# A change to a kernel

A Trainium2 kernel in raw Bass. Each change is traced through the code before it is run; then its result is given, and at the end why.

## The inputs

From the reference program:

~~~python
kernel_name = 'mk_sandwich_d1_jaxref_r4_3895c6'
_drawn_inputs = setup_inputs
def setup_inputs(seed: int=0):
    np.random.seed(seed)
    _w = jnp.asarray
    def _L0_attn_setup():
        import jax, jax.numpy as jnp
        import numpy as np
        import math
        B, S, D = (4, 512, 256)
        H = 16
        HD = D // H
        DL = 64
        LAMBDA_DECAY = 0.01
        key = jax.random.key(seed)
        ks = jax.random.split(key, 8)
        sc = lambda fan_in: 1.0 / math.sqrt(fan_in)
        return {'x': jax.random.normal(ks[0], (B, S, D), dtype=jnp.float32), 'W_q': jax.random.normal(ks[1], (D, D), dtype=jnp.float32) * sc(D), 'W_k': jax.random.normal(ks[2], (D, D), dtype=jnp.float32) * sc(D), 'W_v': jax.random.normal(ks[3], (D, D), dtype=jnp.float32) * sc(D), 'W_o': jax.random.normal(ks[4], (D, D), dtype=jnp.float32) * sc(D), 'W_down_kv': jax.random.normal(ks[5], (D, DL), dtype=jnp.float32) * sc(D), 'W_up_k': jax.random.normal(ks[6], (DL, D), dtype=jnp.float32) * sc(DL), 'W_up_v': jax.random.normal(ks[7], (DL, D), dtype=jnp.float32) * sc(DL)}
    _L0_attn_in = _L0_attn_setup()
    def _L0_ffn_setup():
        import jax, jax.numpy as jnp
        import numpy as np
        HIDDEN = 256
        N_ROUTED = 16
        N_SHARED = 2
        TOP_K = 2
        MID_R = HIDDEN // 4
        MID_S = HIDDEN // 2
        key = jax.random.key(seed)
        ks = jax.random.split(key, 8)
        s = 0.02
        return {'x': jax.random.normal(ks[0], (2, 256, HIDDEN), dtype=jnp.float32), 'router_w': jax.random.normal(ks[1], (HIDDEN, N_ROUTED), dtype=jnp.float32) * s, 'wg_r': jax.random.normal(ks[2], (N_ROUTED, HIDDEN, MID_R), dtype=jnp.float32) * s, 'wu_r': jax.random.normal(ks[3], (N_ROUTED, HIDDEN, MID_R), dtype=jnp.float32) * s, 'wd_r': jax.random.normal(ks[4], (N_ROUTED, MID_R, HIDDEN), dtype=jnp.float32) * s, 'wg_s': jax.random.normal(ks[5], (N_SHARED, HIDDEN, MID_S), dtype=jnp.float32) * s, 'wu_s': jax.random.normal(ks[6], (N_SHARED, HIDDEN, MID_S), dtype=jnp.float32) * s, 'wd_s': jax.random.normal(ks[7], (N_SHARED, MID_S, HIDDEN), dtype=jnp.float32) * s}
    _L0_ffn_in = _L0_ffn_setup()
    _d = {'L0_attn_x': _L0_attn_in['x'], 'L0_attn_W_q': _L0_attn_in['W_q'], 'L0_attn_W_k': _L0_attn_in['W_k'], 'L0_attn_W_v': _L0_attn_in['W_v'], 'L0_attn_W_o': _L0_attn_in['W_o'], 'L0_attn_W_down_kv': _L0_attn_in['W_down_kv'], 'L0_attn_W_up_k': _L0_attn_in['W_up_k'], 'L0_attn_W_up_v': _L0_attn_in['W_up_v'], 'L0_ffn_router_w': _L0_ffn_in['router_w'], 'L0_ffn_wg_r': _L0_ffn_in['wg_r'], 'L0_ffn_wu_r': _L0_ffn_in['wu_r'], 'L0_ffn_wd_r': _L0_ffn_in['wd_r'], 'L0_ffn_wg_s': _L0_ffn_in['wg_s'], 'L0_ffn_wu_s': _L0_ffn_in['wu_s'], 'L0_ffn_wd_s': _L0_ffn_in['wd_s']}
    _x0 = _d['L0_attn_x']
    _d['L0_attn_x'] = jax.random.normal(jax.random.fold_in(jax.random.key(seed), 1), (2, 2048, 256), dtype=_x0.dtype)
    del _x0
    return _d
def setup_inputs(seed=0):
    import zlib
    import numpy as np
    out = dict(_drawn_inputs(seed))
    spreads = {}
    factors = {}
    for name, (base, spread) in spreads.items():
        noise = np.random.default_rng([zlib.crc32(name.encode()), seed]).standard_normal(out[name].shape)
        drawn = base * np.exp(spread * noise) if base else spread * noise
        out[name] = jnp.asarray(drawn.astype(out[name].dtype))
    for name, factor in factors.items():
        out[name] = (out[name] * factor).astype(out[name].dtype)
    return out
~~~

## The kernel

This version passes the check below. Parts that the changes do not touch are left out, as marked.

~~~python
import numpy as np
import concourse.bass as bass
from concourse import mybir
from contextlib import ExitStack
F32 = mybir.dt.float32
U32 = mybir.dt.uint32
I32 = mybir.dt.int32
BF16 = mybir.dt.bfloat16
ALU = mybir.AluOpType
ACT = mybir.ActivationFunctionType
AX = mybir.AxisListType
P = 128
B, S, D = 2, 2048, 256
T = B * S
H, HD = 16, 16
LAT = 64
DECAY = 0.01
KD = D // P
STRIP = 32
KT = S // P
CH = 512
QC = S // CH
CT = CH // P
NB = T // CH
NE, MR = 16, 64
NSH, MS = 2, 128
HT = (NSH * MS + NE * MR) // P
EPT = P // MR
LN_EPS = 1e-5
TOP_EPS = 1e-9
SAFE = 60.0
PRIME = 2
def emit(nc, io):
    ctx = ExitStack()
    with ctx:
        sb = lambda n, s, d=F32: ctx.enter_context(nc.sbuf_tensor(n, s, d))
        sem = lambda n: ctx.enter_context(nc.semaphore(n))
        ident = sb("ident", [P, P])
        small = sb("small", [P, 1152])
        xT = sb("xT", [P, KD, T])
        V_all = sb("V_all", [P, B * H, KT, HD])
        decay = sb("decay", [P, 2, S])
        w_qk = sb("w_qk", [P, 2, KD, D])
        w_unit = sb("w_unit", [P, 2, KD, P])
        stack = sb("stack", [P, 2, 4, S], BF16)
        part = sb("part", [P, 2, 2, 3, CH], BF16)
        work = sb("work", [P, 13312])
        ps = ctx.enter_context(nc.psum_tensor("ps", [P, 8, CH], F32))
        dram = lambda n, s: nc.dram_tensor(n, s, F32, kind="Internal").ap()
        attn_dram = dram("attn_dram", [T, D])
        parts_dram = nc.dram_tensor("parts_dram", [4, 3, B * H, HD, S], BF16, kind="Internal").ap()
# ... lines 52 to 58 left out
def carve(t, at, *shape):
    n = int(np.prod(shape))
    v = t[:, at:at + n]
    names = "abcd"[:len(shape)]
    if len(shape) > 1:
        v = v.rearrange(f"p ({' '.join(names)}) -> p {' '.join(names)}", **{k: s for k, s in zip(names[1:], shape[1:])})
    return v
def prologue(nc, io, sem, ident, xT, V_all, decay, small, w_qk, work, ps, **_):
# ... lines 67 to 77 left out
    xn = carve(work, 8192, 2, CT, D)
    bn = carve(small, 0, NB, CT, 6)
    mv = carve(small, 192, NB, CT, 2)
    ve = carve(small, 256, NB, CT)
    rs = carve(small, 288, NB, CT)
    mhalf = carve(small, 320, CT)
    ident_in, w_in, dec_in = sem("ident_in"), sem("w_in"), sem("dec_in")
    dec_ones = sem("dec_ones")
    x_in = [sem(f"x_in{i}") for i in range(4)]
    kv_sum, kvT_ps, kvT_sb = sem("kv_sum"), sem("kvT_ps"), sem("kvT_sb")
    cT_ps, cT_sb, eff_ps, eff_sb = sem("cT_ps"), sem("cT_sb"), sem("eff_ps"), sem("eff_sb")
    stats, aggr, var_eps, rstd, xn_ready = sem("stats"), sem("aggr"), sem("var_eps"), sem("rstd"), sem("xn_ready")
    half_set, xT_ps, xT_sb, v_ps, v_sb = sem("half_set"), sem("xT_ps"), sem("xT_sb"), sem("v_ps"), sem("v_sb")
    x_dram = io["L0_attn_x"].rearrange("b s d -> (b s) d").rearrange("(n j p) d -> n p j d", j=CT, p=P)
    rows = lambda w: w.rearrange("(k p) n -> p k n", p=P)
    with nc.Block() as block:
        @block.sync
        def _(sp):
# ... lines 96 to 110 left out
        def _(pool):
# ... lines 112 to 117 left out
        def _(dve):
# ... lines 119 to 148 left out
        def _(pe):
# ... lines 150 to 164 left out
            for n in range(NB):
# ... lines 166 to 175 left out
                for j in range(CT):
                    if j % 2 == 0 and n >= 1:
                        pe.wait_ge(v_sb, 2 * (n - 1) + j // 2 + 1)
                    for k in range(KD):
                        at = (n * CT + j) * P
# ... lines 181 to 185 left out
        def _(act):
# ... lines 187 to 200 left out
def attention(nc, io, sb, sem, ident, xT, V_all, decay, small, w_qk, w_unit, stack, part, work, ps, attn_dram, parts_dram, **_):
# ... lines 202 to 206 left out
    split = carve(work, 12288, 2, CH)
# ... lines 208 to 225 left out
    s_ = {n: sem("a_" + n) for n in names}
    s_.update(att_out=sem("a_att_out"), stk0=sem("a_stk0"), stk1=sem("a_stk1"), out0=sem("a_out0"), out1=sem("a_out1"))
    cst_in, vg_set, stack_set, mneg_set = sem("cst_in"), sem("vg_set"), sem("stack_set"), sem("mneg_set")
    wait = lambda eng, name, v: eng.wait_ge(s_[name], v + PRIME)
    prime = lambda eng, *ns: [eng.sem_inc(s_[n], PRIME) for n in ns]
# ... lines 231 to 234 left out
    PPU = P // HD // 2
    ROWS = 6 * HD
# ... lines 237 to 274 left out
    with nc.Block() as block:
        @block.sync
        def _(sp):
            sp.dma_start(dmask, io["c_diag"][0]).then_inc(cst_in, 16)
            sp.dma_start(dmaskT, io["c_diag"][1]).then_inc(cst_in, 16)
            def load_stack(m, par):
                for kind in range(4):
                    for row, pt in enumerate((0, 0, 0, 1, 1, 2) if kind in (QL, QU) else (0, 1, 2, 0, 1, 0)):
                        src = parts_dram[kind, pt, bass.ds(m, 1)].rearrange("o d s -> (o d) s")
                        sp.dma_start(stack[row * HD:(row + 1) * HD, par, kind, :], src).then_inc(s_[f"stk{par}"], 16)
            def store_parts(unit, c, which, k):
                wait(sp, "prep_sb", k + 1)
                for a in range(2):
                    kind = 2 * which + a
                    dst = parts_dram[kind].rearrange("i h d s -> i (h d) s")
                    dst = dst[:, bass.ds(unit * P, P), bass.ds(c * CH, CH)].rearrange("i r s -> r i s")
                    sp.dma_start(dst, part[:, which, a]).then_inc(s_[f"out{which}"], 16)
            def store_att(it):
                wait(sp, "att_sb", 2 * it + 2)
                dst = attn_dram.rearrange("(b t p) (u d) -> b u p t d", b=B, p=P, d=2 * HD)
                sp.dma_start(dst[bass.ds(it // (H // 2), 1), bass.ds(it % (H // 2), 1)].rearrange("b u p t d -> p (b u t) d"), att).then_inc(s_["att_out"], 16)
            def shift_rows(m, par):
                wait(sp, "mx_link", 4 * (m + 1))
                for q in (QL, QU):
                    for i in range(3):
                        dst = stack[ROWS + i:ROWS + i + 1, par, q, :].rearrange("a (t p) -> a t p", p=P)
# ... lines 301 to 330 left out
        def _(pool):
# ... lines 332 to 346 left out
            def place_diagonal(n, par, kt):
# ... lines 348 to 350 left out
                at = slice(kt * P, (kt + 1) * P)
# ... lines 352 to 370 left out
        def _(dve):
            prime(dve, *"proj_free prep_link prep_sb o_sb rden_sb att_sb d_sb mx_mul mx_red mx_all mx_neg mx_link mx_part z_add bd bd_link flag".split())
            def prepare(c, which, k, bank):
                at = slice(c * CH, (c + 1) * CH) if isinstance(c, int) else bass.ds(c * CH, CH)
# ... lines 375 to 390 left out
            def set_flag(slot):
# ... lines 392 to 394 left out
                at = flags[:, slot:slot + 1] if isinstance(slot, int) else flags[:, bass.ds(slot, 1)]
                nc.vector.tensor_scalar(at, bound_new[:, 0:1], SAFE, None, ALU.is_gt).then_inc(s_["flag"], 1)
            def normalise(m, par):
# ... lines 398 to 405 left out
                dst = att[:, :, par * HD:(par + 1) * HD].rearrange("p (c j) d -> p j c d", c=QC)
# ... lines 407 to 416 left out
            def maxima(m, par, bank):
# ... lines 418 to 428 left out
                nc.vector.tensor_scalar(mneg[:, 0:KT], mneg[:, 0:KT], -1.0, None, ALU.mult).then_inc(s_["mx_neg"], 1)
# ... lines 430 to 437 left out
                nc.vector.tensor_tensor(mleft[0:KT], mrow[0:KT], mrow3[0:KT, 0], ALU.subtract).then_inc(s_["mx_link"], 1)
# ... lines 439 to 441 left out
                nc.vector.tensor_tensor(mrow3[0:KT, 2], mleft[0:KT], mrow3[0:KT, 1], ALU.subtract).then_inc(s_["mx_link"], 1)
                for c in range(QC):
                    wait(dve, "z_ps", m * QC + c + 1)
                    nc.vector.tensor_tensor(diag_s[:, par, chunk(c)], diag_s[:, par, chunk(c)], ps[:, bank], ALU.add).then_inc(s_["z_add"], 1)
            for par in range(2):
                nc.vector.memset(stack[ROWS:P, par, QL:QU + 1, :], 0.0).then_inc(stack_set, 1)
                nc.vector.memset(stack[ROWS:P, par, KL:KU + 1, :], 1.0).then_inc(stack_set, 1)
# ... lines 449 to 456 left out
            dve.sem_inc(s_["bd"], 1)
# ... lines 458 to 461 left out
            def pair(it, prep, first, last):
                for par in range(2):
# ... lines 464 to 470 left out
                    if par == 0:
                        wait(dve, "prep_sb", 2 * QC + 2 * it + 2 if prep else 2 * QC + 2 * (NPAIR - PPU))
                        dve.sem_inc(s_["bd"], 1)
# ... lines 474 to 481 left out
        def _(pe):
            prime(pe, *"proj_ps sc_ps pv_done oT_ps d_ps mx_ps mxT_ps z_ps".split())
            def project(at, which, bank):
                for k in range(KD):
                    m = nc.tensor.matmul(ps[:, bank], w_unit[:, which, k], xT[:, k, at:at + CH] if isinstance(at, int) else xT[:, k, bass.ds(at, CH)],
                                         start=k == 0, stop=k == KD - 1)
                m.then_inc(s_["proj_ps"], 1)
# ... lines 489 to 507 left out
            def diagonal(m, par, c, bank):
                for j in range(CT):
                    at = (c * CT + j) * P
# ... lines 511 to 513 left out
            def maxima(m, par, bank):
# ... lines 515 to 526 left out
                nc.tensor.transpose(ps[:, bank, 0:P], mneg, ident[:, :]).then_inc(s_["mxT_ps"], 1)
                wait(pe, "mx_link", 4 * m + 1)
                wait(pe, "mx_rows", (m + 1) * (6 * 16))
                for c in range(QC):
                    if c:
                        wait(pe, "z_add", m * QC + c)
                    nc.tensor.matmul(ps[:, bank], stack[ROWS:ROWS + 3, par, KL, 0:P], stack[ROWS:ROWS + 3, par, QL, chunk(c)],
                                     start=True, stop=True).then_inc(s_["z_ps"], 1)
            wait(pe, "w", 1)
            for k in range(2 * QC):
                if k:
                    wait(pe, "proj_free", k)
                project(k // 2 * CH, k % 2, ACC + 1)
# ... lines 540 to 549 left out
            def pair(it, prep, first, last):
                for par in range(2):
                    n = it * 2 + par
                    idle = ACC + 1 - par
                    end = last and par
                    wait(pe, "vg", n + 1)
                    for s in range(NSTEP):
# ... lines 557 to 559 left out
                        elif not (first and par == 0):
                            products(1 - par, n - 1, NSTEP - 2 + s)
                        scores(par, n, s, 1)
                        if s == 2 and not (first and par == 0):
                            transposes(n - 1, 1 - par)
                        if par == 0 and prep:
                            at = ((it // PPU + 1) // KD) * S + (it % PPU) * CH
                            if s == 5:
                                wait(pe, "w", it + 2)
                                if not first:
                                    wait(pe, "att_sb", n)
                                project(at, 0, idle)
                            if s == 8:
                                wait(pe, "proj_free", 2 * QC + 2 * it + 1)
                                project(at, 1, idle)
                        if s >= NSTEP - QC - 1 and s < NSTEP - 1 and not end:
# ... lines 576 to 578 left out
                            else:
# ... lines 580 to 582 left out
                                elif not (first and par == 0):
# ... lines 584 to 587 left out
                        guarded(pe, it + par, lambda: maxima(n + 1, 1 - par, idle), counts)
            pairs(pe, pair)
            for s in (NSTEP - 2, NSTEP - 1):
                products(1, B * H - 1, s)
            transposes(B * H - 1, 1)
        @block.scalar
        def _(act):
            prime(act, "exp_done", "dexp")
            def pair(it, prep, first, last):
                for par in range(2):
                    n = it * 2 + par
                    wait(act, "d_sb", (n + 1) * QC)
                    wait(act, "z_add", (n + 1) * QC)
                    nc.scalar.activation(diag_s[:, par], diag_s[:, par], ACT.Exp, scale=SCALE).then_inc(s_["dexp"], 1)
                    for s in range(NSTEP):
                        for half in range(2):
                            wait(act, "sc_ps", n * NHALF + 2 * s + half + 1)
                            if half == 0:
                                wait(act, "pv_done", buffer_used(par, n, s))
                            src = ps[:, half_of(s, half):half_of(s, half) + 2].rearrange("p a b -> p (a b)")
                            a, z = half * HALF, (half + 1) * HALF
                            own = s * P
                            parts = [(a, z)] if not a <= own < z else [x for x in ((a, own), (own + P, z)) if x[0] < x[1]]
                            for lo, hi in parts:
# ... lines 612 to 842 stand in the diff
    NR = HT - NSH
    def loop(eng, body):
        with eng.Fori(0, NB // 2) as i:
            for par in range(2):
                body(i * 2 + par, par, i)
# ... lines 848 to 854 stand in the diff
            loop(sp, body)
            for par in range(2):
                sp.wait_ge(out_done[par], 16 * NB // 2 + PRIME)
        @block.gpsimd
        def _(pool):
            for par in range(2):
                pool.sem_inc(out_done[par], PRIME)
            nc.gpsimd.memset(mhalf, -0.5).then_inc(half3, 1)
            pool.wait_ge(half3, 1)
            def body(n, par, i):
                pool.wait_ge(fve, n + 1)
                nc.gpsimd.tensor_tensor(rs, ve, mhalf, ALU.pow).then_inc(frs, 1)
            loop(pool, body)
        @block.scalar
        def _(act):
            act.sem_inc(gate_sb, PRIME)
            def body(n, par, i):
                for h in range(HT):
                    act.wait_ge(g_ps, n * HT + h + 1)
                    if h >= 2:
                        act.wait_ge(hu_sb, n * HT + h - 1 + PRIME)
                    else:
                        act.wait_ge(hu_sb, n * HT + PRIME)
                    nc.scalar.activation(gate[:, h % 2], ps[:, h % 2], ACT.Silu).then_inc(gate_sb, 1)
            loop(act, body)
# ... lines 880 to 886 stand in the diff
                    if h >= 2:
                        pe.wait_ge(gate_sb, n * HT + h - 1 + PRIME)
                    else:
                        pe.wait_ge(gate_sb, n * HT + PRIME)
                    for k in range(KD):
                        m = nc.tensor.matmul(ps[:, h % 2], w_up[:, 0, k, h], x(k), start=k == 0, stop=k == KD - 1)
                    m.then_inc(g_ps, 1)
                    if h >= 2:
                        pe.wait_ge(hu_sb, n * HT + h - 1 + PRIME)
                    else:
                        pe.wait_ge(hu_sb, n * HT + PRIME)
                    if h >= NSH:
                        pe.wait_ge(h_sb, n * NR + max(h - NSH - 1, 0) + PRIME)
                    for k in range(KD):
                        m = nc.tensor.matmul(ps[:, 2 + h % 2], w_up[:, 1, k, h], x(k), start=k == 0, stop=k == KD - 1)
                    m.then_inc(u_ps, 1)
                    if h >= NSH:
                        e = h - NSH
                        nc.tensor.matmul(ps[:, 4 + h % 2], sel[:, e], combT[:, bass.ds(n * CH, CH)], start=True, stop=True).then_inc(c_ps, 1)
                pe.wait_ge(h_sb, (n + 1) * NR + PRIME)
                pe.wait_ge(hu_sb, (n + 1) * HT + PRIME)
                pe.wait_ge(fzn, n + PRIME)
                for j in range(CT):
                    for h in range(HT):
                        m = nc.tensor.matmul(ps[:, 6 + j // 2, (j % 2) * D:(j % 2 + 1) * D], hid[:, par, h, j * P:(j + 1) * P], w_dn[:, h],
                                             start=h == 0, stop=h == HT - 1)
                m.then_inc(dn_ps, 1)
            loop(pe, body)
        @block.vector
        def _(dve):
            for own in (hu_sb, h_sb, fzn):
                dve.sem_inc(own, PRIME)
            def body(n, par, i):
                dve.wait_ge(dn_ps, n + PRIME)
                for h in range(HT):
                    dve.wait_ge(u_ps, n * HT + h + 1)
                    dve.wait_ge(gate_sb, n * HT + h + 1 + PRIME)
                    nc.vector.tensor_tensor(hid[:, par, h], gate[:, h % 2], ps[:, 2 + h % 2], ALU.mult).then_inc(hu_sb, 1)
                    if h >= NSH:
                        dve.wait_ge(c_ps, n * NR + h - NSH + 1)
                        dve.wait_ge(hu_sb, n * HT + h + 1 + PRIME)
                        nc.vector.tensor_tensor(hid[:, par, h], hid[:, par, h], ps[:, 4 + h % 2], ALU.mult).then_inc(h_sb, 1)
                y = lambda j: ps[:, 6 + j // 2, (j % 2) * D:(j % 2 + 1) * D]
                dve.wait_ge(dn_ps, n + 1 + PRIME)
                for j in range(CT):
                    i_ = nc.vector.bn_stats(bn[:, j], y(j))
                i_.then_inc(fchain, 1)
                dve.wait_ge(fchain, n * 2 + 1)
                nc.vector.memset(ve, LN_EPS)
                for j in range(CT):
                    i_ = nc.vector.bn_aggr(mv[:, j], bn[:, j])
                i_.then_inc(fchain, 1)
                dve.wait_ge(fchain, n * 2 + 2)
                nc.vector.tensor_tensor(ve, ve, mv[:, :, 1], ALU.add).then_inc(fve, 1)
                dve.wait_ge(frs, n + 1)
                for j in range(CT):
                    i_ = nc.vector.tensor_scalar(zn[:, j], y(j), mv[:, j, 0:1], rs[:, j:j + 1], ALU.subtract, ALU.mult)
                i_.then_inc(fzn, 1)
                dve.wait_ge(fzn, n + 1 + PRIME)
                dve.wait_ge(out_done[par], i * 16 + PRIME)
                nc.vector.tensor_tensor(res[:, par], zn, x1[:, bass.ds(n * CT, CT), :], ALU.add).then_inc(fres, 1)
            loop(dve, body)
_INS = ["L0_attn_x", "L0_attn_W_q", "L0_attn_W_k", "L0_attn_W_v", "L0_attn_W_o", "L0_attn_W_down_kv", "L0_attn_W_up_k",
        "L0_attn_W_up_v", "L0_ffn_router_w", "L0_ffn_wg_r", "L0_ffn_wu_r", "L0_ffn_wd_r", "L0_ffn_wg_s", "L0_ffn_wu_s",
        "L0_ffn_wd_s"]
def constants():
    t = np.arange(S, dtype=np.float64) - S // 2
    decay = np.exp(np.array([-DECAY, DECAY])[:, None, None] * np.broadcast_to(t, (STRIP, S)))
    s, q = np.arange(P)[:, None], np.arange(P)[None, :]
    diag = np.where(s > q, np.exp(-2 * DECAY * (s - q)), 1.0)
# ... lines 957 to 963 stand in the diff
    import numpy as _np
    import concourse.bacc as _bacc
    from concourse import mybir as _mybir
    from concourse.bass_utils import run_bass_kernel_spmd as _run
    nc = _bacc.Bacc("TRN2", target_bir_lowering=False, num_devices=1)
    arrays, io = {}, {}
    for name, a in [(n, _np.ascontiguousarray(inputs[n])) for n in _INS] + list(constants().items()):
        arrays[f"in_{name}"] = a
        io[name] = nc.dram_tensor(f"in_{name}", a.shape, _mybir.dt.from_np(a.dtype), kind="ExternalInput").ap()
    io["out"] = nc.dram_tensor("out_0", (B, S, D), _mybir.dt.float32, kind="ExternalOutput").ap()
    emit(nc, io)
    r = _run(nc, [arrays], core_ids=[0])
    return r.results[0]["out_0"]
~~~

## The check

Each version is built for the chip and then run in the instruction-level simulator with its race detector on. The run must end, and the outputs must be finite and agree with the reference within bounds. A version can fail by a data race, a semaphore race, a deadlock, NaN or inf, wrong values, a read of memory that it has not written, or a refusal by the build. The simulator fills memory that was never written with NaN and refuses most reads of bytes that still belong to an earlier tile.

## Change 1, to the kernel above

~~~diff
--- before.py
+++ after.py
@@ -612,231 +612,312 @@
                                 e = nc.scalar.activation(probs[:, probs_of(par, s), lo:hi], src[:, lo - a:hi - a], ACT.Exp, scale=SCALE)
                             e.then_inc(s_["exp_done"], 1)
             pairs(act, pair)
-def router(nc, io, sem, ident, xT, V_all, decay, small, w_qk, stack, work, ps, attn_dram, **_):
+def comb_views(decay, w_unit):
+    combT = decay[0:3 * NE].rearrange("p a t -> p (a t)").bitcast(BF16)[:, 0:T]
+    sel = w_unit[0:3 * NE].rearrange("p a k n -> p (a k n)").bitcast(BF16).rearrange("p (h m) -> p h m", m=P)
+    return combT, sel
+def router(nc, io, sem, ident, xT, V_all, decay, small, w_qk, w_unit, stack, part, work, ps, attn_dram, **_):
     x1 = V_all[:, :, :, :].rearrange("p h k d -> p h (k d)")
-    combT = decay[0:NE].rearrange("p a t -> p (a t)")
+    combT, sel = comb_views(decay, w_unit)
+    NT = T // P
     at_in = carve(work, 0, 2, CT, D)
     x_in = carve(work, 2048, 2, CT, D)
     aT = carve(work, 4096, KD, CH)
     yn = carve(work, 5120, CT, D)
     xn = carve(work, 6144, CT, D)
-    x1b = carve(work, 7168, CT, D)
-    x2s = carve(work, 8192, KD, CH)
-    w_r = carve(work, 9216, KD, NE)
-    bn = carve(small, 0, CT, 6)
-    mv = carve(small, 32, CT, 2)
-    ve = carve(small, 48, CT)
-    rs = carve(small, 56, CT)
-    mhalf = carve(small, 64, CT)
-    lmax = carve(small, 72, CT)
-    lsub = carve(small, 80, CT, NE)
-    ex = carve(small, 144, CT, NE)
-    zsum = carve(small, 208, CT)
-    top = carve(small, 216, CT, 8)
-    den = carve(small, 248, CT)
-    wts = carve(small, 256, CT, 2)
-    idxf = carve(small, 272, CT, 8)
-    first = carve(small, 304, CT, NE)
-    comb = carve(small, 368, CT, NE)
-    iota = carve(small, 432, NE)
-    idx = carve(small, 448, CT, 8).bitcast(U32)
+    x1b = carve(work, 7168, 2, CT, D)
+    x2s = carve(work, 9216, KD, CH)
+    w_r = carve(work, 10240, KD, NE)
+    lg = carve(work, 10272, NT, NE)
+    sel_f = carve(work, 12288, HT - NSH, P)[0:3 * NE]
+    bn1, bn2 = carve(small, 0, CT, 6), carve(small, 24, CT, 6)
+    mv1, mv2 = carve(small, 48, CT, 2), carve(small, 56, CT, 2)
+    var1, var2 = carve(small, 64, CT), carve(small, 68, CT)
+    rstd1, rstd2 = carve(small, 72, CT), carve(small, 76, CT)
+    mhalf, neg_mean, shift2 = carve(small, 80, CT), carve(small, 84, CT), carve(small, 88, CT)
+    iota = carve(small, 96, NE)
+    lmax, zsum, den = carve(small, 112, NT), carve(small, 144, NT), carve(small, 176, NT)
+    wts = carve(small, 208, NT, 2)
+    ident_b = carve(small, 272, P // 2).bitcast(BF16)
+    tail = part[:, :, :, :, :].rearrange("p a b i c -> p (a b i c)").bitcast(F32)
+    ex, comb, first = (carve(tail, i * NT * NE, NT, NE) for i in range(3))
+    comb3 = carve(tail, 3 * NT * NE, NT * 3 * NE // 2).bitcast(BF16).rearrange("p (t e) -> p t e", t=NT)
+    top = carve(tail, 2304, NT, 8)
+    idx = carve(tail, 2560, NT, 8).bitcast(U32)
+    idxf = carve(tail, 2816, NT, 8)
+    names = "aT_sb y_used x2_ps x2_sb lg_ps lg_sb x1_used".split()
+    s_ = {n: sem("r_" + n) for n in names}
+    wait = lambda eng, name, v: eng.wait_ge(s_[name], v + PRIME)
+    prime = lambda eng, *ns: [eng.sem_inc(s_[n], PRIME) for n in ns]
     a_in, xr_in, c_in = [sem(f"a_in{i}") for i in range(2)], [sem(f"xr_in{i}") for i in range(2)], sem("c_in")
-    aT_ps, aT_sb, y_ps, dve_c, ve1, rs1, x1_sb, ve2, rs2, xn_sb = (sem(n) for n in (
-        "aT_ps", "aT_sb", "y_ps", "dve_c", "ve1", "rs1", "x1_sb", "ve2", "rs2", "xn_sb"))
-    x2_ps, x2_sb, x2_cp, lg_ps, lsub_sb, ex_sb, comb_sb, cT_ps2, cT_sb2, half2, x1_cp = (sem(n) for n in (
-        "x2_ps", "x2_sb", "x2_cp", "lg_ps", "lsub_sb", "ex_sb", "comb_sb", "cT_ps2", "cT_sb2", "half2", "x1_cp"))
+    aT_ps, y_ps, dve_c, ve1, rs1, x1_sb, ve2, rs2, sh2, xn_sb = (sem(n) for n in (
+        "aT_ps", "y_ps", "dve_c", "ve1", "rs1", "x1_sb", "ve2", "rs2", "sh2", "xn_sb"))
+    top_c, lsub_sb, ex_sb, comb_sb, comb_ps, comb_out, pool_set = (sem(n) for n in (
+        "top_c", "lsub_sb", "ex_sb", "comb_sb", "comb_ps", "comb_out", "pool_set"))
     ffn_in = sem("ffn_in")
     a_dram = attn_dram.rearrange("(n j p) d -> p n j d", j=CT, p=P)
     x_dram = io["L0_attn_x"].rearrange("b s d -> (b s) d").rearrange("(n j p) d -> p n j d", j=CT, p=P)
     w_up, w_dn = ffn_weights(stack)
     w_o = w_qk[:, 0]
+    y_of = lambda par, j: ps[:, 2 + 2 * par + j // 2, (j % 2) * D:(j % 2 + 1) * D]
+    rows_of = lambda n: slice(n * CH, (n + 1) * CH) if isinstance(n, int) else bass.ds(n * CH, CH)
     def loop(eng, body):
         with eng.Fori(0, NB // 2) as i:
             for par in range(2):
                 body(i * 2 + par, par, i)
+    def skewed(eng, body):
+        with eng.Fori(0, NB // 2 - 1) as i:
+            for j in range(2):
+                body(i * 2 + j + 1, 1 - j, False)
+        body(NB - 1, 1, True)
     with nc.Block() as block:
         @block.sync
         def _(sp):
+            sp.dma_start(at_in[:, 0], a_dram[:, 0]).then_inc(a_in[0], 16)
             sp.dma_start(w_o, io["L0_attn_W_o"].rearrange("(k p) n -> p k n", p=P)).then_inc(c_in, 16)
+            sp.dma_start(x_in[:, 0], x_dram[:, 0]).then_inc(xr_in[0], 16)
+            sp.dma_start(at_in[:, 1], a_dram[:, 1]).then_inc(a_in[1], 16)
             sp.dma_start(w_r, io["L0_ffn_router_w"].rearrange("(k p) n -> p k n", p=P)).then_inc(c_in, 16)
             sp.dma_start(iota, io["c_iota"]).then_inc(c_in, 16)
-            sp.dma_start(at_in[:, 0], a_dram[:, 0]).then_inc(a_in[0], 16)
-            sp.dma_start(x_in[:, 0], x_dram[:, 0]).then_inc(xr_in[0], 16)
-            sp.dma_start(at_in[:, 1], a_dram[:, 1]).then_inc(a_in[1], 16)
+            sp.dma_start(sel_f, io["c_sel"]).then_inc(c_in, 16)
             sp.dma_start(x_in[:, 1], x_dram[:, 1]).then_inc(xr_in[1], 16)
             rows = lambda w: w.rearrange("(k p) m -> p k m", p=P)
-            for i, (r, s) in enumerate((("L0_ffn_wg_r", "L0_ffn_wg_s"), ("L0_ffn_wu_r", "L0_ffn_wu_s"))):
-                for e in range(NSH):
-                    sp.dma_start(w_up[:, i, :, e], rows(io[s][e])).then_inc(ffn_in, 16)
-                for e in range(NE):
-                    dst = w_up[:, i, :, NSH + e // EPT, (e % EPT) * MR:(e % EPT + 1) * MR]
-                    sp.dma_start(dst, rows(io[r][e])).then_inc(ffn_in, 16)
+            def reload(n, par):
+                sp.wait_ge(aT_ps, n + 1)
+                sp.dma_start(at_in[:, par], a_dram[:, bass.ds(n + 2, 1)].rearrange("p o j d -> p (o j) d")).then_inc(a_in[par], 16)
+                sp.wait_ge(x1_sb, n + 1)
+                sp.dma_start(x_in[:, par], x_dram[:, bass.ds(n + 2, 1)].rearrange("p o j d -> p (o j) d")).then_inc(xr_in[par], 16)
+            def expert_weights(i, first, count):
+                r, s = ("L0_ffn_wg_r", "L0_ffn_wu_r")[i], ("L0_ffn_wg_s", "L0_ffn_wu_s")[i]
+                for e in range(first, first + count):
+                    if e < NSH:
+                        dst, src = w_up[:, i, :, e], io[s][e]
+                    else:
+                        e -= NSH
+                        dst, src = w_up[:, i, :, NSH + e // EPT, (e % EPT) * MR:(e % EPT + 1) * MR], io[r][e]
+                    sp.dma_start(dst, rows(src)).then_inc(ffn_in, 16)
+            NW = NSH + NE
+            reload(0, 0)
+            expert_weights(0, 0, NW // 2)
+            reload(1, 1)
+            expert_weights(0, NW // 2, NW // 2)
+            reload(2, 0)
+            expert_weights(1, 0, NW // 2)
+            reload(3, 1)
+            expert_weights(1, NW // 2, NW // 2)
+            reload(4, 0)
+            reload(5, 1)
             sp.dma_start(w_dn[:, 0:NSH], io["L0_ffn_wd_s"].rearrange("e m d -> m e d")).then_inc(ffn_in, 16)
             sp.dma_start(w_dn[:, NSH:], io["L0_ffn_wd_r"].rearrange("(h e) m d -> (e m) h d", e=EPT)).then_inc(ffn_in, 16)
-            with sp.Fori(0, NB // 2 - 1) as i:
-                for par in range(2):
-                    n = i * 2 + par
-                    sp.wait_ge(aT_ps, n + 1)
-                    sp.dma_start(at_in[:, par], a_dram[:, bass.ds(n + 2, 1)].rearrange("p o j d -> p (o j) d")).then_inc(a_in[par], 16)
-                    sp.wait_ge(x1_sb, n + 1)
-                    sp.dma_start(x_in[:, par], x_dram[:, bass.ds(n + 2, 1)].rearrange("p o j d -> p (o j) d")).then_inc(xr_in[par], 16)
-            sp.wait_ge(ffn_in, 16 * (2 * (NSH + NE) + 2))
+            sp.wait_ge(ffn_in, 16 * (2 * NW + 2))
         @block.gpsimd
         def _(pool):
-            pool.sem_inc(x2_cp, PRIME)
-            nc.gpsimd.memset(mhalf, -0.5).then_inc(half2, 1)
-            pool.wait_ge(half2, 1)
+            nc.gpsimd.memset(mhalf, -0.5).then_inc(pool_set, 1)
+            nc.gpsimd.tensor_copy(ident_b, ident[:, :]).then_inc(pool_set, 1)
+            pool.wait_ge(pool_set, 2)
             def body(n, par, i):
                 pool.wait_ge(ve1, n + 1)
-                nc.gpsimd.tensor_tensor(rs, ve, mhalf, ALU.pow).then_inc(rs1, 1)
+                nc.gpsimd.tensor_tensor(rstd1, var1, mhalf, ALU.pow).then_inc(rs1, 1)
                 pool.wait_ge(ve2, n + 1)
-                nc.gpsimd.tensor_tensor(rs, ve, mhalf, ALU.pow).then_inc(rs2, 1)
-                pool.wait_ge(x2_sb, 2 * n + 2)
-                nc.gpsimd.tensor_copy(xT[:, :, bass.ds(n * CH, CH)], x2s).then_inc(x2_cp, 1)
+                nc.gpsimd.tensor_tensor(rstd2, var2, mhalf, ALU.pow).then_inc(rs2, 1)
+                pool.wait_ge(rs2, n + 1)
+                nc.gpsimd.tensor_tensor(shift2, neg_mean, rstd2, ALU.mult).then_inc(sh2, 1)
             loop(pool, body)
+            pool.wait_ge(c_in, 4 * 16)
+            nc.gpsimd.tensor_copy(sel, sel_f).then_inc(pool_set, 1)
         @block.vector
         def _(dve):
+            prime(dve, "y_used")
+            LINKS = 5
             def body(n, par, i):
                 count = [0]
                 def link(ins):
                     count[0] += 1
                     ins.then_inc(dve_c, 1)
                     dve.wait_ge(dve_c, n * LINKS + count[0])
-                def stats(src):
-                    for j in range(CT):
-                        i_ = nc.vector.bn_stats(bn[:, j], src(j))
-                    link(i_)
-                    nc.vector.memset(ve, LN_EPS)
-                    for j in range(CT):
-                        i_ = nc.vector.bn_aggr(mv[:, j], bn[:, j])
-                    link(i_)
-                    return nc.vector.tensor_tensor(ve, ve, mv[:, :, 1], ALU.add)
-                y = lambda j: ps[:, 2 + j // 2, (j % 2) * D:(j % 2 + 1) * D]
-                dve.wait_ge(y_ps, n + 1 + PRIME)
-                stats(y).then_inc(ve1, 1)
+                dve.wait_ge(y_ps, n + 1)
+                for j in range(CT):
+                    i_ = nc.vector.bn_stats(bn1[:, j], y_of(par, j))
+                link(i_)
+                nc.vector.memset(var1, LN_EPS)
+                for j in range(CT):
+                    i_ = nc.vector.bn_aggr(mv1[:, j], bn1[:, j])
+                link(i_)
+                nc.vector.tensor_tensor(var1, var1, mv1[:, :, 1], ALU.add).then_inc(ve1, 1)
                 dve.wait_ge(rs1, n + 1)
                 for j in range(CT):
-                    i_ = nc.vector.tensor_scalar(yn[:, j], y(j), mv[:, j, 0:1], rs[:, j:j + 1], ALU.subtract, ALU.mult)
+                    i_ = nc.vector.tensor_scalar(yn[:, j], y_of(par, j), mv1[:, j, 0:1], rstd1[:, j:j + 1], ALU.subtract, ALU.mult)
+                i_.then_inc(s_["y_used"], 1)
+                dve.wait_ge(xr_in[par], i * 16 + 16)
+                wait(dve, "x1_used", n - 1)
+                wait(dve, "y_used", n + 1)
+                nc.vector.tensor_tensor(x1b[:, par], yn, x_in[:, par], ALU.add).then_inc(x1_sb, 1)
+                dve.wait_ge(x1_sb, n + 1)
+                for j in range(CT):
+                    i_ = nc.vector.bn_stats(bn2[:, j], x1b[:, par, j])
                 link(i_)
-                dve.wait_ge(xr_in[par], i * 16 + 16)
-                nc.vector.tensor_tensor(x1b, yn, x_in[:, par], ALU.add).then_inc(x1_sb, 1)
-                dve.wait_ge(x1_sb, n + 1)
-                nc.vector.tensor_copy(x1[:, bass.ds(n * CT, CT), :], x1b)
-                stats(lambda j: x1b[:, j]).then_inc(ve2, 1)
-                dve.wait_ge(rs2, n + 1)
-                for j in range(CT):
-                    i_ = nc.vector.tensor_scalar(xn[:, j], x1b[:, j], mv[:, j, 0:1], rs[:, j:j + 1], ALU.subtract, ALU.mult)
-                i_.then_inc(xn_sb, 1)
-                dve.wait_ge(lg_ps, n + 1 + PRIME)
-                lg = ps[:, 6, 0:CT * NE].rearrange("p (j e) -> p j e", j=CT)
-                bc = lambda v, w: v.unsqueeze(2).to_broadcast([P, CT, w])
-                link(nc.vector.tensor_reduce(lmax, lg, AX.X, ALU.max))
-                nc.vector.tensor_tensor(lsub, lg, bc(lmax, NE), ALU.subtract).then_inc(lsub_sb, 1)
-                dve.wait_ge(ex_sb, n + 1)
-                nc.vector.tensor_reduce(zsum, ex, AX.X, ALU.add)
-                for j in range(CT):
-                    i_ = nc.vector.max(top[:, j], ex[:, j])
+                if i is not None:
+                    wait(dve, "x1_used", n)
+                nc.vector.memset(var2, LN_EPS)
+                for j in range(CT):
+                    i_ = nc.vector.bn_aggr(mv2[:, j], bn2[:, j])
                 link(i_)
-                nc.vector.scalar_tensor_tensor(den, zsum, TOP_EPS, top[:, :, 0], ALU.mult, ALU.add)
-                for j in range(CT):
-                    i_ = nc.vector.max_index(idx[:, j], top[:, j], ex[:, j])
-                link(i_)
-                nc.vector.tensor_copy(idxf, idx)
-                link(nc.vector.tensor_tensor(den, den, top[:, :, 1], ALU.add))
-                link(nc.vector.reciprocal(den, den))
-                link(nc.vector.tensor_tensor(wts, top[:, :, 0:2], bc(den, 2), ALU.mult))
-                for j in range(CT):
-                    i_ = nc.vector.tensor_scalar(first[:, j], iota, idxf[:, j, 0:1], wts[:, j, 0:1], ALU.is_equal, ALU.mult)
-                for j in range(CT):
-                    i_ = nc.vector.tensor_scalar(comb[:, j], iota, idxf[:, j, 1:2], wts[:, j, 1:2], ALU.is_equal, ALU.mult)
-                link(i_)
-                nc.vector.tensor_tensor(comb, comb, first, ALU.add).then_inc(comb_sb, 1)
-                dve.wait_ge(comb_sb, n + 1 + PRIME)
+                nc.vector.tensor_scalar(neg_mean, mv2[:, :, 0], -1.0, None, ALU.mult)
+                link(nc.vector.tensor_tensor(var2, var2, mv2[:, :, 1], ALU.add))
+                dve.sem_inc(ve2, 1)
                 assert count[0] == LINKS, count
-            LINKS = 12
-            for own in (xn_sb, comb_sb):
-                dve.sem_inc(own, PRIME)
-            dve.wait_ge(c_in, 48)
             loop(dve, body)
+            done = [0]
+            def step(ins):
+                done[0] += 1
+                ins.then_inc(top_c, 1)
+                dve.wait_ge(top_c, done[0])
+            bc = lambda v, w: v.unsqueeze(2).to_broadcast([P, NT, w])
+            dve.wait_ge(c_in, 4 * 16)
+            wait(dve, "lg_sb", NB)
+            step(nc.vector.tensor_reduce(lmax, lg, AX.X, ALU.max))
+            nc.vector.tensor_tensor(lg, lg, bc(lmax, NE), ALU.subtract).then_inc(lsub_sb, 1)
+            dve.wait_ge(ex_sb, 1)
+            nc.vector.tensor_reduce(zsum, ex, AX.X, ALU.add)
+            for t in range(NT):
+                i_ = nc.vector.max(top[:, t], ex[:, t])
+            step(i_)
+            nc.vector.scalar_tensor_tensor(den, zsum, TOP_EPS, top[:, :, 0], ALU.mult, ALU.add)
+            for t in range(NT):
+                i_ = nc.vector.max_index(idx[:, t], top[:, t], ex[:, t])
+            step(i_)
+            nc.vector.tensor_copy(idxf, idx)
+            step(nc.vector.tensor_tensor(den, den, top[:, :, 1], ALU.add))
+            nc.vector.tensor_tensor(first, iota.unsqueeze(1).to_broadcast([P, NT, NE]), bc(idxf[:, :, 0], NE), ALU.is_equal)
+            nc.vector.tensor_tensor(comb, iota.unsqueeze(1).to_broadcast([P, NT, NE]), bc(idxf[:, :, 1], NE), ALU.is_equal)
+            step(nc.vector.reciprocal(den, den))
+            step(nc.vector.tensor_tensor(wts, top[:, :, 0:2], bc(den, 2), ALU.mult))
+            nc.vector.tensor_tensor(first, first, bc(wts[:, :, 0], NE), ALU.mult)
+            step(nc.vector.tensor_tensor(comb, comb, bc(wts[:, :, 1], NE), ALU.mult))
+            step(nc.vector.tensor_tensor(comb, comb, first, ALU.add))
+            step(nc.vector.tensor_copy(comb3[:, :, 0:NE], comb))
+            step(nc.vector.tensor_tensor(comb, comb, comb3[:, :, 0:NE], ALU.subtract))
+            step(nc.vector.tensor_copy(comb3[:, :, NE:2 * NE], comb))
+            nc.vector.tensor_tensor(comb3[:, :, 2 * NE:], comb, comb3[:, :, NE:2 * NE], ALU.subtract).then_inc(comb_sb, 1)
+            for n in range(0, NB, 2):
+                dve.wait_ge(comb_ps, n + 1)
+                nc.vector.tensor_copy(combT[:, n * CH:(n + 1) * CH], ps[0:3 * NE, n]).then_inc(comb_out, 1)
         @block.tensor
         def _(pe):
-            for own in (y_ps, lg_ps):
-                pe.sem_inc(own, PRIME)
-            pe.wait_ge(c_in, 48)
-            def body(n, par, i):
+            prime(pe, "x2_ps", "lg_ps")
+            def transpose_att(n, par, i):
                 pe.wait_ge(a_in[par], i * 16 + 16)
-                pe.wait_ge(aT_sb, n * 2 + PRIME)
+                wait(pe, "lg_sb", n - 2)
                 for k in range(KD):
                     for j in range(CT):
                         m = nc.tensor.transpose(ps[:, k, j * P:(j + 1) * P], at_in[:, par, j, k * P:(k + 1) * P], ident[:, :])
                 m.then_inc(aT_ps, 1)
-                pe.wait_ge(aT_sb, 2 * n + 2 + PRIME)
-                pe.wait_ge(xn_sb, n + PRIME)
+            def project(n, par):
+                wait(pe, "aT_sb", 2 * n + 2)
+                wait(pe, "y_used", n - 1)
                 for j in range(CT):
                     for k in range(KD):
-                        m = nc.tensor.matmul(ps[:, 2 + j // 2, (j % 2) * D:(j % 2 + 1) * D], aT[:, k, j * P:(j + 1) * P], w_o[:, k],
-                                             start=k == 0, stop=k == KD - 1)
+                        m = nc.tensor.matmul(y_of(par, j), aT[:, k, j * P:(j + 1) * P], w_o[:, k], start=k == 0, stop=k == KD - 1)
                 m.then_inc(y_ps, 1)
-                pe.wait_ge(xn_sb, n + 1 + PRIME)
+            def transpose_normed(n):
+                pe.wait_ge(xn_sb, n + 1)
+                wait(pe, "x2_sb", 2 * n)
                 for k in range(KD):
                     for j in range(CT):
-                        m = nc.tensor.transpose(ps[:, 4 + k, j * P:(j + 1) * P], xn[:, j, k * P:(k + 1) * P], ident[:, :])
-                m.then_inc(x2_ps, 1)
-                pe.wait_ge(x2_sb, 2 * n + 2)
-                pe.wait_ge(comb_sb, n + PRIME)
+                        m = nc.tensor.transpose(ps[:, 6 + k, j * P:(j + 1) * P], xn[:, j, k * P:(k + 1) * P], ident[:, :])
+                m.then_inc(s_["x2_ps"], 1)
+            def logits(n, copied):
+                wait(pe, "x2_sb", 2 * n + 2)
+                wait(pe, "aT_sb", copied)
                 for j in range(CT):
                     for k in range(KD):
-                        m = nc.tensor.matmul(ps[:, 6, j * NE:(j + 1) * NE], x2s[:, k, j * P:(j + 1) * P], w_r[:, k],
+                        m = nc.tensor.matmul(ps[:, 0, j * NE:(j + 1) * NE], x2s[:, k, j * P:(j + 1) * P], w_r[:, k],
                                              start=k == 0, stop=k == KD - 1)
-                m.then_inc(lg_ps, 1)
-                pe.wait_ge(comb_sb, n + 1 + PRIME)
-                pe.wait_ge(cT_sb2, n + PRIME)
-                for j in range(CT):
-                    m = nc.tensor.transpose(ps[0:NE, 7, j * P:(j + 1) * P], comb[:, j], ident[:, :])
-                m.then_inc(cT_ps2, 1)
-            loop(pe, body)
+                m.then_inc(s_["lg_ps"], 1)
+            pe.wait_ge(c_in, 4 * 16)
+            transpose_att(0, 0, 0)
+            project(0, 0)
+            transpose_att(1, 1, 0)
+            def body(n, par, last):
+                project(n, par)
+                if not last:
+                    transpose_att(n + 1, 1 - par, (n + 1 - (1 - par)) // 2)
+                transpose_normed(n - 1)
+                logits(n - 1, 2 * NB if last else 2 * n + 4)
+            skewed(pe, body)
+            transpose_normed(NB - 1)
+            logits(NB - 1, 2 * NB)
+            pe.wait_ge(pool_set, 2)
+            pe.wait_ge(comb_sb, 1)
+            wait(pe, "lg_sb", NB)
+            for n in range(NB):
+                for j in range(CT):
+                    m = nc.tensor.matmul(ps[0:3 * NE, n, j * P:(j + 1) * P], comb3[:, n * CT + j], ident_b, start=True, stop=True)
+                m.then_inc(comb_ps, 1)
         @block.scalar
         def _(act):
-            for own in (aT_sb, cT_sb2):
-                act.sem_inc(own, PRIME)
-            def body(n, par, i):
+            prime(act, "aT_sb", "x2_sb", "lg_sb", "x1_used")
+            def copy_att(n):
                 act.wait_ge(aT_ps, n + 1)
-                act.wait_ge(y_ps, n + PRIME)
                 for k in range(KD):
-                    nc.scalar.copy(aT[:, k], ps[:, k]).then_inc(aT_sb, 1)
-                act.wait_ge(x2_ps, n + 1)
-                act.wait_ge(lg_ps, n + PRIME)
-                act.wait_ge(x2_cp, n + PRIME)
+                    nc.scalar.copy(aT[:, k], ps[:, k]).then_inc(s_["aT_sb"], 1)
+            def second_norm(n, par):
+                act.wait_ge(sh2, n + 1)
+                wait(act, "x2_ps", n)
+                for j in range(CT):
+                    i_ = nc.scalar.activation(xn[:, j], x1b[:, par, j], ACT.Identity, bias=shift2[:, j:j + 1], scale=rstd2[:, j:j + 1])
+                i_.then_inc(xn_sb, 1)
+                at = slice(n * CT, (n + 1) * CT) if isinstance(n, int) else bass.ds(n * CT, CT)
+                nc.scalar.copy(x1[:, at, :], x1b[:, par]).then_inc(s_["x1_used"], 1)
+            def copy_normed(n):
+                wait(act, "x2_ps", n + 1)
+                wait(act, "lg_ps", n)
                 for k in range(KD):
-                    nc.scalar.copy(x2s[:, k], ps[:, 4 + k]).then_inc(x2_sb, 1)
-                act.wait_ge(lsub_sb, n + 1)
-                nc.scalar.activation(ex, lsub, ACT.Exp).then_inc(ex_sb, 1)
-                act.wait_ge(cT_ps2, n + 1)
-                nc.scalar.copy(combT[:, bass.ds(n * CH, CH)], ps[0:NE, 7]).then_inc(cT_sb2, 1)
-            loop(act, body)
+                    nc.scalar.copy(x2s[:, k], ps[:, 6 + k])
+                    nc.scalar.copy(xT[:, k, rows_of(n)], ps[:, 6 + k]).then_inc(s_["x2_sb"], 1)
+            def copy_logits(n):
+                wait(act, "lg_ps", n + 1)
+                at = slice(n * CT, (n + 1) * CT) if isinstance(n, int) else bass.ds(n * CT, CT)
+                nc.scalar.copy(lg[:, at, :], ps[:, 0, 0:CT * NE].rearrange("p (j e) -> p j e", j=CT)).then_inc(s_["lg_sb"], 1)
+            copy_att(0)
+            copy_att(1)
+            def body(n, par, last):
+                second_norm(n - 1, 1 - par)
+                if not last:
+                    copy_att(n + 1)
+                copy_normed(n - 1)
+                copy_logits(n - 1)
+            skewed(act, body)
+            second_norm(NB - 1, 1)
+            copy_normed(NB - 1)
+            copy_logits(NB - 1)
+            act.wait_ge(lsub_sb, 1)
+            nc.scalar.activation(ex, lg, ACT.Exp).then_inc(ex_sb, 1)
+            for n in range(1, NB, 2):
+                act.wait_ge(comb_ps, n + 1)
+                nc.scalar.copy(combT[:, n * CH:(n + 1) * CH], ps[0:3 * NE, n]).then_inc(comb_out, 1)
 def ffn_weights(stack):
     big = stack[:, :, :, :].rearrange("p a b s -> p (a b s)").bitcast(F32)
     n = 2 * KD * HT * P
     w_up = big[:, 0:n].rearrange("p (i k h m) -> p i k h m", i=2, k=KD, h=HT)
     w_dn = big[:, n:n + HT * D].rearrange("p (h d) -> p h d", h=HT)
     return w_up, w_dn
-def experts(nc, io, sem, ident, xT, V_all, decay, small, w_qk, part, stack, work, ps, **_):
+def experts(nc, io, sem, xT, V_all, decay, small, w_unit, part, stack, work, ps, **_):
     x1 = V_all[:, :, :, :].rearrange("p h k d -> p h (k d)")
-    combT = decay[0:NE].rearrange("p a t -> p (a t)")
+    combT, sel = comb_views(decay, w_unit)
     w_up, w_dn = ffn_weights(stack)
     hid = carve(work, 0, 2, HT, CH)
     gate = carve(work, 10240, 2, CH)
     tail = part[:, :, :, :, :].rearrange("p a b i c -> p (a b i c)").bitcast(F32)
     zn = tail[:, 0:CT * D].rearrange("p (j d) -> p j d", j=CT)
     res = tail[:, CT * D:3 * CT * D].rearrange("p (a j d) -> p a j d", a=2, j=CT)
-    sel = w_qk[0:NE].rearrange("p a k n -> p (a k n)").rearrange("p (h m) -> p h m", m=P)
     bn = carve(small, 0, CT, 6)
     mv = carve(small, 32, CT, 2)
     ve = carve(small, 48, CT)
     rs = carve(small, 56, CT)
     mhalf = carve(small, 64, CT)
-    sel_in, g_ps, u_ps, c_ps, gate_sb, hu_sb, h_sb, dn_ps = (sem(n) for n in (
-        "sel_in", "g_ps", "u_ps", "c_ps", "gate_sb", "hu_sb", "h_sb", "dn_ps"))
+    g_ps, u_ps, c_ps, gate_sb, hu_sb, h_sb, dn_ps = (sem(n) for n in (
+        "g_ps", "u_ps", "c_ps", "gate_sb", "hu_sb", "h_sb", "dn_ps"))
     fchain, fve, frs, fzn, fres, half3 = (sem(n) for n in ("fchain", "fve", "frs", "fzn", "fres", "half3"))
     out_done = [sem(f"out_done{i}") for i in range(2)]
     out_dram = io["out"].rearrange("b s d -> (b s) d").rearrange("(n j p) d -> p n j d", j=CT, p=P)
@@ -848,7 +929,6 @@
     with nc.Block() as block:
         @block.sync
         def _(sp):
-            sp.dma_start(sel, io["c_sel"]).then_inc(sel_in, 16)
             def body(n, par, i):
                 sp.wait_ge(fres, n + 1)
                 sp.dma_start(out_dram[:, bass.ds(n, 1)].rearrange("p o j d -> p (o j) d"), res[:, par]).then_inc(out_done[par], 16)
@@ -880,7 +960,6 @@
         @block.tensor
         def _(pe):
             pe.sem_inc(dn_ps, PRIME)
-            pe.wait_ge(sel_in, 16)
             def body(n, par, i):
                 for h in range(HT):
                     x = lambda k: xT[:, k, bass.ds(n * CH, CH)]
@@ -957,7 +1036,7 @@
     sel = np.zeros((NE, HT - NSH, P))
     for e in range(NE):
         sel[e, e // EPT, (e % EPT) * MR:(e % EPT + 1) * MR] = 1.0
-    out = {"c_ident": np.eye(P), "c_decay": decay, "c_diag": np.stack([diag, diag.T]), "c_sel": sel,
+    out = {"c_ident": np.eye(P), "c_decay": decay, "c_diag": np.stack([diag, diag.T]), "c_sel": np.tile(sel, (3, 1, 1)),
            "c_iota": np.tile(np.arange(NE), (P, 1))}
     return {k: np.ascontiguousarray(v, dtype=np.float32) for k, v in out.items()}
 def kernel(**inputs):
~~~

### Trace

1. Hunks, in order.
   - `comb_views`: `combT` becomes bf16 on 48 partitions of `decay`, `sel` bf16 on 48 partitions of `w_unit`.
   - Router views: `x1b` doubled; `lg`, `sel_f`, batched top-2 buffers in `part`; separate statistics for the two norms; new semaphores.
   - Sync: load order, unrolled `reload`, expert weights interleaved.
   - Pool: `shift2`, `ident_b`, cast of `sel`.
   - Vector: five links per tile, then one batched top-2.
   - Tensor and Scalar: skewed by one tile, `y` on banks 2-3/4-5, `x2` on 6-7, logits on bank 0, final transposes on all banks.
   - `experts`: takes views, drops `sel_in` and the `c_sel` load. Constants: `c_sel` tiled three times.

2. Do the views fit? In `work`: `x1b` 7168-9216, `x2s` to 10240, `w_r` to 10272, `lg` (32*16=512) to 10784, `sel_f` 12288+8*128=13312, exactly the size. `part` holds 2*2*3*512=6144 bf16 = 3072 words: `ex`, `comb`, `first` to 1536, `comb3` 768 words to 2304, `top` to 2560, `idx` to 2816, `idxf` to 3072. In `small`, `wts` ends at 272 and `ident_b` at 336. `sel` is 512 words = 1024 bf16 = 8*128. `decay` gives 8192 bf16, cut to T=4096. Nothing overlaps.

3. Who writes `combT`, `sel`, `ident_b` before their reads? `sel` is cast after `pool.wait_ge(c_in, 4 * 16)`, and there are four `c_in` loads: `w_o`, `w_r`, `iota`, `sel_f`. Its readers are in the next Block. `ident_b` is covered by `pe.wait_ge(pool_set, 2)`; the third increment is issued only after Pool has itself seen 2, so it cannot stand in for one of the first two. The lines of `emit` that call the phases are left out; `attention` already took `w_unit` and `experts` `part`.

4. Sync counts. Initial loads bring tiles 0 and 1; `reload(0..5)` brings 2..7. In body n=1 (par 1), `transpose_att(2, 0, (2-0)//2)` waits `a_in[0]` for 32: initial load plus `reload(0)`. For n=6, par 0, tile 7 has index 3 and waits 64 on `a_in[1]`: initial plus reloads 1, 3, 5. Each reload waits `aT_ps` n+1 and `x1_sb` n+1, the last reads of those slots. Weights total 36+2 loads, and `2 * NW + 2` is 38. `stack` has no other router user.

5. Banks 0 and 1. `transpose_att(n+1)` follows `project(n)`, which waits `aT_sb` 2n+2, so the old columns are copied. It also waits `lg_sb` n-1, covering logits 0..n-2, the latest issued by then. Then `logits(n-1)` waits `aT_sb` 2n+4, so `copy_att(n+1)` has left bank 0. After the last trip: `logits(7)` has no attention transpose ahead; could it overwrite logits 6 while being copied? It waits `x2_sb` 16, posted by `copy_normed(7)`, which ScalarE runs after `copy_logits(6)`. The Trainium skill states that ScalarE's queue is strict FIFO, and the increment comes with the later copy. Closed.

6. `aT` reuse: `copy_att(1)` waits `aT_ps` 2, whose transpose follows `project(0)` on TensorE; the Trainium skill's TensorE page has matmuls completing in program order. So the reads of `aT` are finished. The same holds for n+1 after `project(n)`.

7. Banks 2-5: `project(n)` waits `y_used` n-1, meaning VectorE finished tile n-2, the former owner of that pair. For n=0 the wait is 1, met by the prime of 2. Banks 6-7: `transpose_normed(n)` waits `x2_sb` 2n, and each tile posts two. `x2s` is rewritten only after `lg_ps` n.

8. VectorE per tile. Links: `bn1`, `mv1`, `bn2`, `mv2`, `var2` = 5 = `LINKS`. `x1b[:, par]` waits `x1_used` n-1, so tile n-2 is through `second_norm`. Does rewriting `var2` or `neg_mean` catch Pool still reading? `wait(dve, "x1_used", n)` means ScalarE used shift n-1, so Pool's `sh2` for n-1 is done. `rstd2` and `shift2` are rewritten after `ve2` n+1, which follows that wait, so ScalarE's reads are over. `var1` is rewritten only after `rs1` of the former tile. `ve2` is raised by `dve.sem_inc` after the linked add has completed; `neg_mean` was issued before that add. Pool waits `rs2` before using `rstd2`.

9. ScalarE: `xn` is rewritten after `x2_ps` n, its read by the earlier transposes. `activation` with `[P,1]` scale and bias is legal; x*rstd - mean*rstd is the norm.

10. Is there a cycle? VectorE tile n needs `second_norm(n-1)` in ScalarE body n; that needs `sh2` n (VectorE tile n-1) and `copy_logits(n-2)` ahead of it; that needs `logits(n-2)` in TensorE body n-1, needing `xn_sb` n-1 and `copy_att(n)`, both earlier in ScalarE body n-1. `transpose_att(n)` needs reload n-2, needing `x1_sb` up to n-2 from reload n-3, an earlier VectorE tile. First trip: `second_norm(0)` waits only tile 0. Last: body 7 asks `aT_sb` 16, given by ScalarE body 6. All edges point to earlier work.

11. Batched top-2. `lg_sb` NB covers all 32 rows of tiles. `lsub_sb` precedes Exp, `ex_sb` precedes its reads. `idxf` is written just ahead of the `den` add that is waited on. The two is_equal results precede two waited steps before being multiplied; `first` is multiplied just before the waited `comb` step. `comb3` gets high, middle and low bf16 parts, each residual taken after a step. Weights keep the former expression ex/(zsum*eps+top1+top2).

12. Final transposes: `comb3` tile [128,48] against `ident_b` [128,128] gives [48,128]; eight banks, four column blocks each, no accumulation across blocks. Is any bank still read? `comb_sb` follows VectorE's y reads, and `lg_sb` NB follows ScalarE's reads of 0, 1, 6, 7. VectorE drains even banks and ScalarE odd ones, each after `comb_ps` n+1, while TensorE has moved to another bank. `comb_out` is never waited on; the Block's end separates the experts, as it already does for `x1` and `xT`.

13. Experts: the sum over 48 rows restores the weight of expert pairs, since `np.tile(sel, (3, 1, 1))` repeats the selector beneath each part. Both operands are bf16, the output fp32. Removing `pe.wait_ge(sel_in, 16)` goes with removing the load.

14. Weighing: no ordering gap, count error or illegal operand was found. The riskiest new access is `logits` writing bank 0, shared with attention transposes; `wait(pe, "aT_sb", copied)` and `wait(pe, "lg_sb", n - 2)` close it. The forecast is a pass, with residual doubt over unseen call lines and builder handling of the new register expressions.

Verdict before the run: it passes the check (chance of passing: 83 in 100).

### Result

The version passed the check.

## Why change 1 passed

A near version failed with a data race:

~~~text
RaceCondition: Single-core race (core 0)
READ(small) without proper synchronization with prior op WRITE(small) which is DVE instruction #904, but this READ is only synchronized with DVE instructions through #903.
Prior Instruction I-10610 : DVE TensorScalarPtr out=[dt.float32@small_set+176:[[1152, 128], [1, 32]]] in=[dt.float32@small_set+144:[[1152, 128], [1, 32]], 0.000000001, dt.float32@part_set+2304:[[3072, 128], [8, 32]]] op0=AluOpType.mult reverse0=False op1=AluOpType.add reverse1=False apply_transpose=False is_tensor_scalar_addr=False is_scalar_tensor_tensor=True is_tensor_tensor_scan=False negate_second_output=False 
[cut]
~~~

From that version to this one:

~~~diff
--- before.py
+++ after.py
@@ -783,7 +783,7 @@
                 i_ = nc.vector.max(top[:, t], ex[:, t])
             step(i_)
+            nc.vector.scalar_tensor_tensor(den, zsum, TOP_EPS, top[:, :, 0], ALU.mult, ALU.add)
             for t in range(NT):
                 i_ = nc.vector.max_index(idx[:, t], top[:, t], ex[:, t])
-            nc.vector.scalar_tensor_tensor(den, zsum, TOP_EPS, top[:, :, 0], ALU.mult, ALU.add)
             step(i_)
             nc.vector.tensor_copy(idxf, idx)
~~~

The batched top-2 could have broken at `den`, where the near version did. `step(i_)` attaches its increment to the last `max_index`, whatever else has been issued since. VectorE therefore waits only for what was issued up to that `max_index`. Here `nc.vector.scalar_tensor_tensor(den, zsum, ...)` stands before the `max_index` loop, so the wait covers it before `step(nc.vector.tensor_tensor(den, den, top[:, :, 1], ALU.add))` reads `den`.

The near version issues the `den` write after the loop but still increments on `i_`. Its message says the read is "only synchronized with DVE instructions through #903", while the write of `dt.float32@small_set+176` is #904. `den` is `carve(small, 176, NT)`, and the inputs at +144 and `part_set+2304` are `zsum` and `top`. The reader is cut off; it is likely the `den` add. The kernel before the change had the same order: `den` write, `max_index` loop, `link(i_)`.

The deciding rule, coverage only up to the signalling instruction, comes from the message. The Trainium skill's VectorE page agrees that the pipeline drain does not make a same-engine read-after-write safe. It also reports that one intervening VectorE instruction removed the stale read; `tensor_copy(idxf, idx)` stands between here, so damage on a chip is unclear and not run.

The trace in hindsight. The forecast was right. Steps 5 to 8 and 10 closed the cross-engine risks with correct counts, and step 11 walked the batched top-2. Step 11 omits the place the near run exposes: it covers `idxf`, `first`, `comb` and the later `den` add, but not the `scalar_tensor_tensor` write of `den` or the fact that `step(i_)` signals from the last `max_index`. Step 3 left the call lines in `emit` open, as they are not printed; step 14 kept a doubt over register expressions. The pass settles both for build and simulator.

To carry over. When an increment is attached to a saved instruction such as `i_` after a loop, check that every result the following wait must cover was issued before that instruction, not merely before the line that attaches the increment.
